# A change to a kernel

A Trainium2 kernel in raw Bass. Each change is traced through the code before it is run; then its result is given, and at the end why.

## The inputs

From the reference program:

~~~python
kernel_name = 'mk_adj_resnorm_d2_adj_r2_35a902'
_drawn_inputs = setup_inputs
def setup_inputs(seed: int=0):
    np.random.seed(seed)
    _w = jnp.asarray
    def _rec_inputs():
        import jax
        import jax.numpy as jnp
        _gk = jax.random.key(seed)
        x = 7.22e-05 + 1 * jax.random.normal(jax.random.fold_in(_gk, 1), (4096, 256), jnp.float32)
        _w = (1.0 + jnp.arange(4096, dtype=jnp.float32)) ** (-0.5)
        _w = _w / _w.mean()
        _pij = jnp.clip(0.00390625 * _w[:, None] * _w[None, :], 0.0, 1.0)
        _a = jax.random.uniform(jax.random.fold_in(_gk, 2), (4096, 4096)) < _pij
        _a = jnp.logical_or(_a, jnp.eye(4096, dtype=bool))
        _af = _a.astype(jnp.float32)
        _af = _af * jax.random.uniform(jax.random.fold_in(_gk, 3), (4096, 4096), jnp.float32, 0.05, 1)
        adj = _af
        return (x, adj)
    x, adj = _rec_inputs()
    def _L0_gnn_setup():
        import jax, jax.numpy as jnp
        import numpy as np
        N = 8192
        F_IN = 256
        F_OUT = 256
        key = jax.random.key(seed)
        k = jax.random.split(key, 6)
        h = jax.random.normal(k[0], (N, F_IN), dtype=jnp.float32)
        adj = jax.random.uniform(k[1], (N, N), dtype=jnp.float32)
        W_neigh = jax.random.normal(k[2], (F_OUT, F_IN), dtype=jnp.float32) * (1.0 / np.sqrt(F_IN))
        b_neigh = jax.random.normal(k[3], (F_OUT,), dtype=jnp.float32) * 0.01
        W_self = jax.random.normal(k[4], (F_OUT, F_IN), dtype=jnp.float32) * (1.0 / np.sqrt(F_IN))
        b_self = jax.random.normal(k[5], (F_OUT,), dtype=jnp.float32) * 0.01
        return {'h': h, 'adj': adj, 'W_neigh': W_neigh, 'b_neigh': b_neigh, 'W_self': W_self, 'b_self': b_self}
    _L0_gnn_all = _L0_gnn_setup()
    _L0_gnn_in = {k: v for k, v in _L0_gnn_all.items() if k in ('W_neigh', 'b_neigh', 'W_self', 'b_self')}
    del _L0_gnn_all
    def _L1_gnn_setup():
        import jax, jax.numpy as jnp
        import numpy as np
        N = 4096
        DIN = 256
        DOUT = 256
        key = jax.random.key(seed)
        k1, k2, k3 = jax.random.split(key, 3)
        x = jax.random.normal(k1, (N, DIN), dtype=jnp.float32)
        adj = jax.random.uniform(k2, (N, N), dtype=jnp.float32)
        W = jax.random.normal(k3, (DIN, DOUT), dtype=jnp.float32) * (1.0 / np.sqrt(DIN))
        b = jnp.zeros((DOUT,), dtype=jnp.float32)
        return {'x': x, 'adj': adj, 'W': W, 'b': b}
    _L1_gnn_all = _L1_gnn_setup()
    _L1_gnn_in = {k: v for k, v in _L1_gnn_all.items() if k in ('W', 'b')}
    del _L1_gnn_all
    return {'x': x, 'adj': adj, 'L0_gnn_W_neigh': _L0_gnn_in['W_neigh'], 'L0_gnn_b_neigh': _L0_gnn_in['b_neigh'], 'L0_gnn_W_self': _L0_gnn_in['W_self'], 'L0_gnn_b_self': _L0_gnn_in['b_self'], 'L1_gnn_W': _L1_gnn_in['W'], 'L1_gnn_b': _L1_gnn_in['b']}
def setup_inputs(seed=0):
    import zlib
    import numpy as np
    out = dict(_drawn_inputs(seed))
    spreads = {'L1_gnn_b': (0.0, 0.1)}
    factors = {'L0_gnn_b_neigh': 8.0, 'L0_gnn_b_self': 8.0}
    for name, (base, spread) in spreads.items():
        noise = np.random.default_rng([zlib.crc32(name.encode()), seed]).standard_normal(out[name].shape)
        drawn = base * np.exp(spread * noise) if base else spread * noise
        out[name] = jnp.asarray(drawn.astype(out[name].dtype))
    for name, factor in factors.items():
        out[name] = (out[name] * factor).astype(out[name].dtype)
    return out
~~~

## The kernel

This version passes the check below. Lines that stand in the diff are not repeated here, as marked.

~~~python
import numpy as np
import concourse.bass as bass
from concourse import mybir
from contextlib import ExitStack
N = 4096
F = 256
P = 128
FH = F // P
JT = N // P
IB = 512
NB = N // IB
TB = IB // P
UJ = 2
NU = JT // UJ
UW = UJ * IB
RING = 4
XC = 4
NXC = JT // XC
ZOWN = JT - TB
EPS_DEG = 1e-5
EPS_NORM = 1e-5
TINY = 1e-35
def build(nc, x_nat, xt_in, adj_in, wn_in, bn_in, ws_in, bs_in, w1_in, b1_in, out):
    f32 = mybir.dt.float32
    f32r = mybir.dt.float32r
    ALU = mybir.AluOpType
    ACT = mybir.ActivationFunctionType
    ctx = ExitStack()
    with ctx:
        def sb(name, shape, dt=f32):
            return ctx.enter_context(nc.sbuf_tensor(name, shape, dt))
        def sem(name):
            return ctx.enter_context(nc.semaphore(name))
        x1_dram = nc.dram_tensor("x1_scratch", [NB, TB, P, F], f32, kind="Internal").ap()
        xs = sb("xs", [P, JT, 2, F], f32r)
        zs = sb("zs", [P, ZOWN, 2, F], f32r)
        raw = sb("raw", [P, RING, UW])
        hi = sb("hi", [P, RING, UW], f32r)
        lo = sb("lo", [P, RING, UW], f32r)
        acc = sb("acc", [P, 2, UW])
        st_hi = sb("st_hi", [P, FH, IB], f32r)
# ... lines 42 to 48 stand in the diff
        bias0 = sb("bias0", [P, F])
        bias1 = sb("bias1", [P, F])
        bias_s = sb("bias_s", [P, F])
        ones = sb("ones", [P, 1])
        free_mark = sb("free_mark", [P, 1])
        root_in = sb("root_in", [P, 2 * TB])
        root = sb("root", [P, 2 * TB])
        inv_root = sb("inv_root", [P, 2 * TB])
        newton = sb("newton", [P, 2 * TB])
        rs = root_in[:, TB:2 * TB]
        rstd = inv_root[:, 0:TB]
        pos = sb("pos", [P, TB])
        rdeg = sb("rdeg", [P, TB])
        d_all = sb("d_all", [P, JT])
        d_cur = sb("d_cur", [P, TB])
        stats = sb("stats", [P, TB, 6])
        mv = sb("mv", [P, TB, 2])
        nmr = sb("nmr", [P, TB])
# ... lines 67 to 94 stand in the diff
            return zs[:, bass.ds(e * TB + t, 1)]
        def moving_weight(layer, part, k):
            if layer == 0:
                return wn[:, part, k, :]
            return (w1_lo if part else w1_hi)[:, k, :]
        def stationary(layer, part, jt, f):
            if layer == 0:
                return xs[:, jt, part, f * P:(f + 1) * P]
            src = zs[:, jt] if jt < ZOWN else xs[:, jt - ZOWN]
            return src[:, part, f * P:(f + 1) * P]
        def layers(eng, one_block, last_epilogue):
            for layer in range(2):
                one_block(layer, 0, 0, None if layer == 0 else (0, NB - 1))
                with eng.Fori(1, NB - 1, 2) as b:
                    one_block(layer, b, 1, (layer, b - 1))
                    one_block(layer, b + 1, 0, (layer, b))
                one_block(layer, NB - 1, 1, (layer, NB - 2))
            last_epilogue((1, NB - 1))
        @block.sync
        def _(sp):
            def load_x(c):
                if c >= 2:
# ... lines 117 to 158 stand in the diff
            pool.memset(ones[:, :], 1.0).then_inc(ones_set, 1)
# ... lines 160 to 176 stand in the diff
                                       scale=rstd[:, t:t + 1]).then_inc(x1_ready, 1)
                    act.wait_ge(x1_ready, (n + 1) * TB)
                    if layer == 0:
# ... lines 180 to 320 stand in the diff
                            dve.tensor_copy(a, raw[:, slot(u), :]).then_inc(acc_done, 1)
# ... lines 322 to 396 stand in the diff
    from concourse.bass_utils import run_bass_kernel_spmd
    as_np = np.asarray
    x, adj = as_np(x), as_np(adj)
    def contraction_rows(w):
        return np.ascontiguousarray(w.reshape(FH, P, F).transpose(1, 0, 2))
    arrays = {
        "x_nat": np.ascontiguousarray(x.reshape(NB, TB, P, F).transpose(0, 2, 1, 3)),
        "xt": np.ascontiguousarray(x.T.reshape(FH, P, NB, IB).transpose(2, 1, 0, 3)),
        "adj_t": np.ascontiguousarray(adj.T.reshape(NU, UJ, P, NB, IB).transpose(3, 0, 2, 1, 4))
                   .reshape(NB, NU, P, UW),
        "wn": contraction_rows(as_np(L0_gnn_W_neigh).T),
        "bn": as_np(L0_gnn_b_neigh),
        "ws": contraction_rows(as_np(L0_gnn_W_self).T),
        "bs": as_np(L0_gnn_b_self),
        "w1": contraction_rows(as_np(L1_gnn_W)),
        "b1": as_np(L1_gnn_b),
    }
    nc = bacc.Bacc("TRN2", target_bir_lowering=False, num_devices=1)
    args = [nc.dram_tensor(name, a.shape, mybir.dt.from_np(a.dtype), kind="ExternalInput").ap()
            for name, a in arrays.items()]
    out = nc.dram_tensor("out", (NB, TB, P, F), mybir.dt.float32, kind="ExternalOutput").ap()
    build(nc, *args, out)
    r = run_bass_kernel_spmd(nc, [arrays], core_ids=[0])
    return r.results[0]["out"].reshape(N, F)
~~~

## The check

Each version is built for the chip and then run in the instruction-level simulator with its race detector on. The run must end, and the outputs must be finite and agree with the reference within bounds. A version can fail by a data race, a semaphore race, a deadlock, NaN or inf, wrong values, a read of memory that it has not written, or a refusal by the build. The simulator fills memory that was never written with NaN and refuses most reads of bytes that still belong to an earlier tile.

## Change 1, to the kernel above

~~~diff
--- before.py
+++ after.py
@@ -42,7 +42,7 @@
         st_lo = sb("st_lo", [P, FH, IB], f32r)
         xt = sb("xt_sb", [P, FH, IB])
         wn = sb("wn_sb", [P, 2, FH, F], f32r)
-        ws = sb("ws_sb", [P, FH, F])
+        ws = sb("ws_sb", [P, 2, FH, F], f32r)
         w1_hi, w1_lo = xs[:, TB], xs[:, TB + 1]
         res = sb("res", [P, TB, F])
         tt = sb("tt", [P, TB, F])
@@ -67,28 +67,33 @@
         ps_main = [ctx.enter_context(nc.psum_tensor(f"ps_main{i}", [P, FH, IB], f32)) for i in range(2)]
         ps_epi = ctx.enter_context(nc.psum_tensor("ps_epi", [P, TB, 2 * F], f32))
         raw_full = [sem(f"raw_full{s}") for s in range(RING)]
+        x_first_full, xh_first, xl_first = sem("x_first_full"), sem("xh_first"), sem("xl_first")
         x_full = [sem(f"x_full{s}") for s in range(2)]
-        wn_full, w1_full, ws_full, bias_full = sem("wn_full"), sem("w1_full"), sem("ws_full"), sem("bias_full")
+        wn_full, ws_full, w1_full, bias_full = sem("wn_full"), sem("ws_full"), sem("w1_full"), sem("bias_full")
         xt_full, res_full = sem("xt_full"), sem("res_full")
         tt_stored = sem("tt_stored")
         ones_set = sem("ones_set")
         xh_ready, xl_ready = sem("xh_ready"), sem("xl_ready")
         wh_ready, wl_ready = sem("wh_ready"), sem("wl_ready")
+        xth_ready, xtl_ready = sem("xth_ready"), sem("xtl_ready")
         h_ready, l_ready, acc_done = sem("h_ready"), sem("l_ready"), sem("acc_done")
         unit_done = sem("unit_done")
         sth_ready, stl_ready = sem("sth_ready"), sem("stl_ready")
         rs_summed, rs_copied = sem("rs_summed"), sem("rs_copied")
-        self_done, tile_done, tile_read = sem("self_done"), sem("tile_done"), sem("tile_read")
+        tile_done, tile_read = sem("tile_done"), sem("tile_read")
         root_ready, root_taken = sem("root_ready"), sem("root_taken")
         norm_ready = sem("norm_ready")
         d_ready = sem("d_ready")
         x1_ready, zh_ready, z_ready = sem("x1_ready"), sem("zh_ready"), sem("z_ready")
+        half_done, y_ready = sem("half_done"), sem("y_ready")
         dve_chain = sem("dve_chain")
         block = ctx.enter_context(nc.Block())
         def slot(u):
             return u % RING
         def is_last(e):
             return isinstance(e, int) and e == NB - 1
+        def is_first(b):
+            return isinstance(b, int) and b == 0
         def z_tile(t, e):
             if is_last(e):
                 return xs[:, t:t + 1]
@@ -117,42 +122,54 @@
                     sp.wait_ge(xl_ready, c - 1)
                 dst = (res, tt)[c % 2]
                 sp.dma_start(dst[:, :, :], x_nat[c]).then_inc(x_full[c % 2], 16)
-            def one_block(layer, b, parity, epi):
-                g0 = b * NU + layer * NB * NU
-                for u in range(NU):
-                    if not (epi is None and u < RING):
-                        sp.wait_ge(l_ready, g0 + (u - RING + 1))
-                        if layer == 0:
-                            sp.wait_ge(acc_done, g0 + (u - RING + 1))
-                        elif epi[0] == 0 and u == 0:
-                            sp.wait_ge(acc_done, NB * NU)
-                    sp.dma_start(raw[:, slot(u), :], adj_in[b, u]).then_inc(raw_full[slot(u)], 16)
-                    if epi is None:
-                        if u % 2 == 0:
-                            load_x(u // 2)
-                        if u == 3:
-                            sp.dma_start(xt[:, :, 0:F], wn_in).then_inc(wn_full, 16)
-                            sp.dma_start(ws[:, :, :], ws_in).then_inc(ws_full, 16)
-                            for dst, src in ((bias0, bn_in), (bias_s, bs_in), (bias1, b1_in)):
-                                sp.dma_start(dst[:, :], src.rearrange("(a n) -> a n", a=1).to_broadcast([P, F]))\
-                                  .then_inc(bias_full, 16)
-                    elif u == 2:
-                        load_epilogue(*epi)
-                    elif u == 9 and epi[0] == 0 and is_last(epi[1]):
-                        sp.wait_ge(self_done, NB)
-                        sp.dma_start(xt[:, :, 0:F], w1_in).then_inc(w1_full, 16)
-            def load_epilogue(layer, e):
-                if layer == 0:
-                    sp.wait_ge(wl_ready, 1)
-                    sp.dma_start(xt[:, :, :], xt_in[e]).then_inc(xt_full, 16)
-                    sp.wait_ge(xl_ready, NXC)
+            def load_x_first():
+                sp.dma_start(res[:, 0:UJ, :], x_nat[0, :, 0:UJ, :]).then_inc(x_first_full, 16)
+            def load_weights():
+                sp.dma_start(xt[:, :, 0:F], wn_in).then_inc(wn_full, 16)
+                sp.dma_start(xt[:, :, F:2 * F], ws_in).then_inc(ws_full, 16)
+                for dst, src in ((bias0, bn_in), (bias_s, bs_in), (bias1, b1_in)):
+                    sp.dma_start(dst[:, :], src.rearrange("(a n) -> a n", a=1).to_broadcast([P, F]))\
+                      .then_inc(bias_full, 16)
+            def load_xt(b, u):
+                if u != (6 if is_first(b) else 3):
+                    return
+                if is_first(b):
+                    sp.wait_ge(wl_ready, 2)
+                sp.dma_start(xt[:, :, :], xt_in[b]).then_inc(xt_full, 16)
+            def load_residual(layer, e):
                 if layer == 1:
                     sp.wait_ge(tt_stored, (NB + 1) * 16)
                 rows = x_nat[e] if layer == 0 else x1_dram[e].rearrange("t p f -> p t f")
                 sp.dma_start(res[:, :, :], rows).then_inc(res_full, 16)
+            def one_block(layer, b, parity, epi):
+                g0 = b * NU + layer * NB * NU
+                for u in range(NU):
+                    if epi is None and u == 0:
+                        load_x_first()
+                    if not (epi is None and u < RING):
+                        sp.wait_ge(l_ready, g0 + (u - RING + 1))
+                        if layer == 0 or (is_first(b) and u < RING):
+                            sp.wait_ge(acc_done, g0 + (u - RING + 1))
+                    sp.dma_start(raw[:, slot(u), :], adj_in[b, u]).then_inc(raw_full[slot(u)], 16)
+                    if layer == 0:
+                        load_xt(b, u)
+                    if epi is None:
+                        if u == 0:
+                            sp.dma_start(res[:, UJ:XC, :], x_nat[0, :, UJ:XC, :]).then_inc(x_full[0], 16)
+                        elif u % 2 == 1 and u < NU - 1:
+                            load_x((u + 1) // 2)
+                        if u == 2:
+                            load_weights()
+                    elif u == 2:
+                        load_residual(*epi)
+                        if layer == 1 and is_first(b):
+                            sp.dma_start(xt[:, :, 0:F], w1_in).then_inc(w1_full, 16)
             def last_epilogue(epi):
-                load_epilogue(*epi)
-                sp.wait_ge(tt_stored, (2 * NB + 1) * 16)
+                load_residual(*epi)
+                for t in range(TB // 2):
+                    sp.wait_ge(y_ready, t + 1)
+                    sp.dma_start(out[NB - 1, t], tt[:, t, :]).then_inc(tt_stored, 16)
+                sp.wait_ge(tt_stored, (2 * NB + TB) * 16)
             layers(sp, one_block, last_epilogue)
         @block.gpsimd
         def _(pool):
@@ -160,17 +177,22 @@
             pool.memset(free_mark[:, :], 0.0).then_inc(tt_stored, 16)
         @block.scalar
         def _(act):
-            def epilogue(layer, e, v):
+            def split_hi(dst, src):
+                return act.activation(dst, src, ACT.Copy)
+            def prologue(b, v):
+                if v == 9:
+                    act.wait_ge(xt_full, (b + 1) * 16)
+                    split_hi(st_hi[:, :, :], xt[:, :, :]).then_inc(xth_ready, 1)
+            def epilogue(layer, e, parity, v):
                 n = e + layer * NB
                 if v == 3:
                     act.wait_ge(unit_done, (n + 1) * NU)
-                    ps = ps_main[parity_of[0]]
-                    act.activation(st_hi[:, :, :], ps[:, :, :], ACT.Copy).then_inc(sth_ready, 1)
-                if v == 10:
+                    split_hi(st_hi[:, :, :], ps_main[parity][:, :, :]).then_inc(sth_ready, 1)
+                if v == 11:
                     act.wait_ge(root_ready, n + 1)
                     m = 2 * TB if layer == 0 else TB
                     act.activation(root[:, 0:m], root_in[:, 0:m], ACT.Sqrt).then_inc(root_taken, 1)
-                if v == 12:
+                if v == 13:
                     act.wait_ge(norm_ready, n + 1)
                     for t in range(TB):
                         act.activation(tt[:, t, :], tt[:, t, :], ACT.Identity, bias=nmr[:, t:t + 1],
@@ -180,141 +202,206 @@
                         for t in range(TB):
                             act.activation(z_tile(t, e)[:, 0, 0, :], tt[:, t, :], ACT.Copy,
                                            scale=d_cur[:, t:t + 1]).then_inc(zh_ready, 1)
-                        act.dma_start(x1_dram[e].rearrange("t p f -> p t f"), tt[:, :, :]).then_inc(tt_stored, 16)
-                    else:
-                        act.dma_start(out[e].rearrange("t p f -> p t f"), tt[:, :, :]).then_inc(tt_stored, 16)
-            parity_of = [0]
+                    dst = (x1_dram if layer == 0 else out)[e]
+                    act.dma_start(dst.rearrange("t p f -> p t f"), tt[:, :, :]).then_inc(tt_stored, 16)
             def one_block(layer, b, parity, epi):
-                parity_of[0] = 1 - parity
                 g0 = b * NU + layer * NB * NU
                 k0 = b * (NU // RING) + layer * NB * (NU // RING)
                 for u in range(NU):
                     if epi is None:
-                        if u % 2 == 0:
+                        if u == 0:
+                            act.wait_ge(x_first_full, 16)
+                            split_hi(xs[:, 0:UJ, 0, :], res[:, 0:UJ, :]).then_inc(xh_first, 1)
+                        elif u % 2 == 1:
                             c = u // 2
+                            at = slice(c * XC if c else UJ, (c + 1) * XC)
+                            rows = slice(0 if c else UJ, XC)
                             act.wait_ge(x_full[c % 2], 16 * (c // 2 + 1))
-                            act.activation(xs[:, c * XC:(c + 1) * XC, 0, :], (res, tt)[c % 2][:, :, :],
-                                           ACT.Copy).then_inc(xh_ready, 1)
+                            split_hi(xs[:, at, 0, :], (res, tt)[c % 2][:, rows, :]).then_inc(xh_ready, 1)
                         if u == 5:
                             act.wait_ge(wn_full, 16)
-                            act.activation(wn[:, 0], xt[:, :, 0:F], ACT.Copy).then_inc(wh_ready, 1)
+                            split_hi(wn[:, 0], xt[:, :, 0:F]).then_inc(wh_ready, 1)
+                            act.wait_ge(ws_full, 16)
+                            split_hi(ws[:, 0], xt[:, :, F:2 * F]).then_inc(wh_ready, 1)
                     else:
-                        epilogue(*epi, u)
-                        if epi[0] == 0 and is_last(epi[1]) and u == 11:
+                        epilogue(*epi, 1 - parity, u)
+                        if layer == 1 and is_first(b) and u == 6:
                             act.wait_ge(w1_full, 16)
-                            act.activation(w1_hi, xt[:, :, 0:F], ACT.Copy).then_inc(wh_ready, 1)
+                            split_hi(w1_hi, xt[:, :, 0:F]).then_inc(wh_ready, 1)
+                    if layer == 0:
+                        prologue(b, u)
                     act.wait_ge(raw_full[slot(u)], (k0 + (u // RING + 1)) * 16)
                     if not (epi is None and u < RING):
                         act.wait_ge(unit_done, g0 + (u - RING + 1))
-                    act.activation(hi[:, slot(u), :], raw[:, slot(u), :], ACT.Copy).then_inc(h_ready, 1)
+                    split_hi(hi[:, slot(u), :], raw[:, slot(u), :]).then_inc(h_ready, 1)
             def last_epilogue(epi):
-                parity_of[0] = 1
-                for v in range(NU):
-                    epilogue(*epi, v)
+                for f in range(FH):
+                    act.wait_ge(half_done, f + 1)
+                    split_hi(st_hi[:, f, :], ps_main[1][:, f, :]).then_inc(sth_ready, 1)
+                act.wait_ge(root_ready, 2 * NB)
+                act.activation(root[:, 0:TB], root_in[:, 0:TB], ACT.Sqrt).then_inc(root_taken, 1)
+                act.wait_ge(norm_ready, 2 * NB)
+                for t in range(TB // 2, TB):
+                    act.activation(tt[:, t, :], tt[:, t, :], ACT.Identity, bias=nmr[:, t:t + 1],
+                                   scale=rstd[:, t:t + 1]).then_inc(x1_ready, 1)
+                for i, t in enumerate(range(TB // 2, TB)):
+                    act.wait_ge(x1_ready, (2 * NB - 1) * TB + i + 1)
+                    act.dma_start(out[NB - 1, t], tt[:, t, :]).then_inc(tt_stored, 16)
             layers(act, one_block, last_epilogue)
-        LINKS = (3 + 3 * TB + 5, 1 + 2 * TB + 5)
+        LINKS = (4 + 3 * TB + 5, 1 + 2 * TB + 5)
         @block.vector
         def _(dve):
-            parity_of = [0]
             links = [0, 0]
             def link(ins):
                 links[0] += 1
-                ins.then_inc(dve_chain, 1)
+                return ins.then_inc(dve_chain, 1)
+            def linked():
                 dve.wait_ge(dve_chain, links[1] + links[0])
-            def epilogue(layer, e, v):
-                n = e + layer * NB
-                if v == 0:
-                    links[0] = 0
-                links[1] = e * LINKS[layer] + (NB * LINKS[0] if layer else 0)
-                if v == 3:
-                    dve.wait_ge(sth_ready, n + 1)
-                    ps = ps_main[parity_of[0]]
-                    dve.tensor_tensor(st_lo[:, :, :], ps[:, :, :], st_hi[:, :, :].bitcast(f32),
-                                      ALU.subtract).then_inc(stl_ready, 1)
-                if v == 4 and layer == 0:
+            def split_lo(dst, src, hi_part):
+                return dve.tensor_tensor(dst, src, hi_part.bitcast(f32), ALU.subtract)
+            def prologue(b, v, p):
+                if (v, p) == (9, 1):
+                    dve.wait_ge(xth_ready, b + 1)
+                    split_lo(st_lo[:, :, :], xt[:, :, :], st_hi[:, :, :]).then_inc(xtl_ready, 1)
+            def begin(layer, e):
+                links[0], links[1] = 0, e * LINKS[layer] + (NB * LINKS[0] if layer else 0)
+            def degrees(e, p):
+                if p == 0:
                     dve.wait_ge(rs_summed, e + 1)
                     link(dve.tensor_copy(rs, ps_epi[:, TB - 1, 0:TB]))
+                if p == 1:
+                    linked()
                     link(dve.tensor_scalar(rdeg[:, :], rs, EPS_DEG, None, ALU.add))
+                    dve.tensor_scalar(pos[:, :], rs, 0.0, None, ALU.is_gt).then_inc(rs_copied, 1)
+                if p == 2:
+                    linked()
                     link(dve.reciprocal(rdeg[:, :], rdeg[:, :]))
-                    dve.tensor_scalar(pos[:, :], rs, 0.0, None, ALU.is_gt).then_inc(rs_copied, 1)
-                    dve.tensor_scalar(rs, rs, TINY, None, ALU.max)
-                if v == 4 and layer == 1:
+                    link(dve.tensor_scalar(rs, rs, TINY, None, ALU.max))
+            def scale_product(layer, n, t):
+                dve.wait_ge(tile_done, n * TB + (t + 1))
+                if t == 0:
+                    dve.wait_ge(tt_stored, (n + 1) * 16)
+                    linked()
+                ins = dve.scalar_tensor_tensor(
+                    out=tt[:, t, :], in0=ps_epi[:, t, 0:F], scalar=(rdeg, d_cur)[layer][:, t:t + 1],
+                    in1=(bias0, bias1)[layer][:, :], op0=ALU.mult, op1=ALU.add)
+                if layer == 0:
+                    link(ins)
+                else:
+                    ins.then_inc(tile_read, 1)
+            def add_self(n, t):
+                linked()
+                dve.tensor_tensor(tt[:, t, :], ps_epi[:, t, F:2 * F], tt[:, t, :], ALU.add)\
+                   .then_inc(tile_read, 1)
+            def add_residual(n, t):
+                if t == 0:
+                    dve.wait_ge(res_full, (n + 1) * 16)
+                dve.wait_ge(tile_read, n * TB + (t + 1))
+                link(dve.scalar_tensor_tensor(out=tt[:, t, :], in0=tt[:, t, :], scalar=0.0, in1=res[:, t, :],
+                                              op0=ALU.max, op1=ALU.add))
+            def take_stats(t):
+                linked()
+                link(dve.bn_stats(stats[:, t, :], tt[:, t, :]))
+            def aggregate(ts):
+                for t in ts:
+                    last = dve.bn_aggr(mv[:, t, :], stats[:, t, :])
+                link(last)
+            def root_argument():
+                linked()
+                dve.tensor_scalar(root_in[:, 0:TB], mv[:, :, 1], EPS_NORM, None, ALU.add).then_inc(root_ready, 1)
+            def newton_step(layer, n, step):
+                m = 2 * TB if layer == 0 else TB
+                r, q, a = inv_root[:, 0:m], newton[:, 0:m], root_in[:, 0:m]
+                if step == 0:
+                    dve.wait_ge(root_taken, n + 1)
+                    link(dve.reciprocal(r, root[:, 0:m]))
+                if step == 1:
+                    linked()
+                    link(dve.scalar_tensor_tensor(out=q, in0=a, scalar=-0.5, in1=r, op0=ALU.mult, op1=ALU.mult))
+                if step == 2:
+                    linked()
+                    link(dve.tensor_tensor(q, q, r, ALU.mult))
+                if step == 3:
+                    linked()
+                    link(dve.scalar_tensor_tensor(out=r, in0=q, scalar=1.5, in1=r, op0=ALU.add, op1=ALU.mult))
+            def norm_scales(layer, e):
+                linked()
+                if layer == 0:
+                    r_sum = inv_root[:, TB:2 * TB]
+                    dve.tensor_tensor(d_cur[:, :], r_sum, pos[:, :], ALU.mult).then_inc(d_ready, 1)
+                    dve.tensor_tensor(d_all[:, bass.ds(e * TB, TB)], r_sum, pos[:, :], ALU.mult)
+                dve.scalar_tensor_tensor(out=nmr[:, :], in0=mv[:, :, 0], scalar=-1.0, in1=rstd,
+                                         op0=ALU.mult, op1=ALU.mult).then_inc(norm_ready, 1)
+            def z_lo(n, e, t):
+                dve.wait_ge(zh_ready, n * TB + (t + 1))
+                z = z_tile(t, e)
+                dve.scalar_tensor_tensor(out=z[:, 0, 1, :], in0=tt[:, t, :], scalar=d_cur[:, t:t + 1],
+                                         in1=z[:, 0, 0, :].bitcast(f32), op0=ALU.mult,
+                                         op1=ALU.subtract).then_inc(z_ready, 1)
+            def epilogue(layer, e, parity, v, p):
+                n = e + layer * NB
+                if (v, p) == (0, 0):
+                    begin(layer, e)
+                if (v, p) == (3, 0):
+                    dve.wait_ge(sth_ready, n + 1)
+                    split_lo(st_lo[:, :, :], ps_main[parity][:, :, :], st_hi[:, :, :]).then_inc(stl_ready, 1)
+                if v == 4 and layer == 0:
+                    degrees(e, p)
+                if (v, p) == (4, 0) and layer == 1:
                     link(dve.tensor_copy(d_cur[:, :], d_all[:, bass.ds(e * TB, TB)]))
                 if 5 <= v < 5 + TB:
-                    t = v - 5
-                    dve.wait_ge(tile_done, n * TB + (t + 1))
-                    if t == 0:
-                        dve.wait_ge(tt_stored, (n + 1) * 16)
-                    row, prod = tt[:, t, :], ps_epi[:, t]
+                    if p == 0:
+                        scale_product(layer, n, v - 5)
+                    if p == 1 and layer == 0:
+                        add_self(n, v - 5)
+                    if p == 2:
+                        add_residual(n, v - 5)
+                if 6 <= v < 6 + TB and p == 1:
+                    take_stats(v - 6)
+                if (v, p) == (5 + TB, 2):
+                    linked()
+                    aggregate(range(TB))
+                if (v, p) == (10, 1):
+                    root_argument()
+                if (v, p) in ((11, 1), (11, 2), (12, 0), (12, 1)):
+                    newton_step(layer, n, 2 * (v - 11) + p - (1 if v == 11 else 0))
+                if (v, p) == (12, 2):
+                    norm_scales(layer, e)
+                if v >= 14 and p in (0, 2) and layer == 0:
+                    z_lo(n, e, 2 * (v - 14) + p // 2)
+            def one_block(layer, b, parity, epi):
+                g0 = b * NU + layer * NB * NU
+                def place(u, p):
+                    if epi is not None:
+                        epilogue(*epi, 1 - parity, u, p)
                     if layer == 0:
-                        link(dve.scalar_tensor_tensor(out=row, in0=prod[:, 0:F], scalar=rdeg[:, t:t + 1],
-                                                      in1=bias0[:, :], op0=ALU.mult, op1=ALU.add))
-                        dve.tensor_tensor(row, prod[:, F:2 * F], row, ALU.add).then_inc(tile_read, 1)
-                        dve.wait_ge(tile_read, n * TB + (t + 1))
-                    else:
-                        dve.scalar_tensor_tensor(out=row, in0=prod[:, 0:F], scalar=d_cur[:, t:t + 1],
-                                                 in1=bias1[:, :], op0=ALU.mult, op1=ALU.add)\
-                           .then_inc(tile_read, 1)
-                        dve.wait_ge(tile_read, n * TB + (t + 1))
-                    if t == 0:
-                        dve.wait_ge(res_full, (n + 1) * 16)
-                    link(dve.scalar_tensor_tensor(out=row, in0=row, scalar=0.0, in1=res[:, t, :],
-                                                  op0=ALU.max, op1=ALU.add))
-                    link(dve.bn_stats(stats[:, t, :], row))
-                if v == 9:
-                    for t in range(TB):
-                        last = dve.bn_aggr(mv[:, t, :], stats[:, t, :])
-                    link(last)
-                    dve.tensor_scalar(root_in[:, 0:TB], mv[:, :, 1], EPS_NORM, None, ALU.add)\
-                       .then_inc(root_ready, 1)
-                if v == 10:
-                    m = 2 * TB if layer == 0 else TB
-                    dve.wait_ge(root_taken, n + 1)
-                    r, q, a = inv_root[:, 0:m], newton[:, 0:m], root_in[:, 0:m]
-                    link(dve.reciprocal(r, root[:, 0:m]))
-                    link(dve.scalar_tensor_tensor(out=q, in0=a, scalar=-0.5, in1=r, op0=ALU.mult, op1=ALU.mult))
-                    link(dve.tensor_tensor(q, q, r, ALU.mult))
-                    link(dve.scalar_tensor_tensor(out=r, in0=q, scalar=1.5, in1=r, op0=ALU.add, op1=ALU.mult))
-                    if layer == 0:
-                        r_sum = inv_root[:, TB:2 * TB]
-                        dve.tensor_tensor(d_cur[:, :], r_sum, pos[:, :], ALU.mult).then_inc(d_ready, 1)
-                        dve.tensor_tensor(d_all[:, bass.ds(e * TB, TB)], r_sum, pos[:, :], ALU.mult)
-                    dve.scalar_tensor_tensor(out=nmr[:, :], in0=mv[:, :, 0], scalar=-1.0, in1=rstd,
-                                             op0=ALU.mult, op1=ALU.mult).then_inc(norm_ready, 1)
-                if v == 13 and layer == 0:
-                    for t in range(TB):
-                        dve.wait_ge(zh_ready, n * TB + (t + 1))
-                        z = z_tile(t, e)
-                        dve.scalar_tensor_tensor(out=z[:, 0, 1, :], in0=tt[:, t, :], scalar=d_cur[:, t:t + 1],
-                                                 in1=z[:, 0, 0, :].bitcast(f32), op0=ALU.mult,
-                                                 op1=ALU.subtract).then_inc(z_ready, 1)
-            def one_block(layer, b, parity, epi):
-                parity_of[0] = 1 - parity
-                g0 = b * NU + layer * NB * NU
+                        prologue(b, u, p)
                 for u in range(NU):
                     if epi is None:
-                        if u % 2 == 0:
+                        if u == 0:
+                            dve.wait_ge(xh_first, 1)
+                            split_lo(xs[:, 0:UJ, 1, :], res[:, 0:UJ, :], xs[:, 0:UJ, 0, :]).then_inc(xl_first, 1)
+                        elif u % 2 == 1:
                             c = u // 2
+                            at = slice(c * XC if c else UJ, (c + 1) * XC)
+                            rows = slice(0 if c else UJ, XC)
                             dve.wait_ge(xh_ready, c + 1)
-                            at = slice(c * XC, (c + 1) * XC)
-                            dve.tensor_tensor(xs[:, at, 1, :], (res, tt)[c % 2][:, :, :],
-                                              xs[:, at, 0, :].bitcast(f32), ALU.subtract).then_inc(xl_ready, 1)
+                            split_lo(xs[:, at, 1, :], (res, tt)[c % 2][:, rows, :], xs[:, at, 0, :])\
+                                .then_inc(xl_ready, 1)
                         if u == 5:
-                            dve.wait_ge(wh_ready, 1)
-                            dve.tensor_tensor(wn[:, 1], xt[:, :, 0:F], wn[:, 0].bitcast(f32),
-                                              ALU.subtract).then_inc(wl_ready, 1)
+                            for i, (w, cols) in enumerate(((wn, slice(0, F)), (ws, slice(F, 2 * F)))):
+                                dve.wait_ge(wh_ready, i + 1)
+                                split_lo(w[:, 1], xt[:, :, cols], w[:, 0]).then_inc(wl_ready, 1)
                         if u == 7:
                             dve.wait_ge(bias_full, 48)
                             dve.tensor_tensor(bias0[:, :], bias0[:, :], bias_s[:, :], ALU.add)
-                    else:
-                        epilogue(*epi, u)
-                        if epi[0] == 0 and is_last(epi[1]) and u == 11:
-                            dve.wait_ge(wh_ready, 2)
-                            dve.tensor_tensor(w1_lo, xt[:, :, 0:F], w1_hi.bitcast(f32),
-                                              ALU.subtract).then_inc(wl_ready, 1)
+                    elif layer == 1 and is_first(b) and u == 6:
+                        dve.wait_ge(wh_ready, 3)
+                        split_lo(w1_lo, xt[:, :, 0:F], w1_hi).then_inc(wl_ready, 1)
+                    place(u, 0)
                     dve.wait_ge(h_ready, g0 + (u + 1))
-                    dve.tensor_tensor(lo[:, slot(u), :], raw[:, slot(u), :], hi[:, slot(u), :].bitcast(f32),
-                                      ALU.subtract).then_inc(l_ready, 1)
+                    split_lo(lo[:, slot(u), :], raw[:, slot(u), :], hi[:, slot(u), :]).then_inc(l_ready, 1)
+                    place(u, 1)
                     if layer == 0:
                         a = acc[:, parity, :]
                         if u == 0:
@@ -322,75 +409,102 @@
                         else:
                             dve.wait_ge(acc_done, g0 + u)
                             dve.tensor_tensor(a, a, raw[:, slot(u), :], ALU.add).then_inc(acc_done, 1)
+                    place(u, 2)
+                assert epi is None or links[0] == LINKS[epi[0]], links
             def last_epilogue(epi):
-                parity_of[0] = 1
-                for v in range(NU):
-                    epilogue(*epi, v)
+                layer, e = epi
+                n = e + layer * NB
+                begin(layer, e)
+                link(dve.tensor_copy(d_cur[:, :], d_all[:, e * TB:(e + 1) * TB]))
+                for f in range(FH):
+                    dve.wait_ge(sth_ready, n + 1 + f)
+                    split_lo(st_lo[:, f, :], ps_main[1][:, f, :], st_hi[:, f, :]).then_inc(stl_ready, 1)
+                for t in range(TB):
+                    scale_product(layer, n, t)
+                    add_residual(n, t)
+                    take_stats(t)
+                linked()
+                aggregate(range(TB))
+                root_argument()
+                for step in range(4):
+                    newton_step(layer, n, step)
+                norm_scales(layer, e)
+                dve.wait_ge(norm_ready, 2 * NB)
+                for t in range(TB // 2):
+                    dve.tensor_scalar(tt[:, t, :], tt[:, t, :], rstd[:, t:t + 1], nmr[:, t:t + 1],
+                                      ALU.mult, ALU.add).then_inc(y_ready, 1)
             layers(dve, one_block, last_epilogue)
         @block.tensor
         def _(pe):
-            def epilogue(layer, e, u):
+            def product(ps, rows, weight):
+                passes = [(st_hi, 0), (st_hi, 1), (st_lo, 0)]
+                for k in range(FH):
+                    for q, (st, part) in enumerate(passes):
+                        last = pe.matmul(ps, st[:, k, rows], weight(part, k),
+                                         start=(k == 0 and q == 0), stop=(k == FH - 1 and q == 2))
+                return last
+            def prologue(b, u):
+                if 9 <= u < 9 + TB:
+                    t = u - 9
+                    if t == 0:
+                        pe.wait_ge(wl_ready, 2)
+                        pe.wait_ge(xtl_ready, b + 1)
+                    product(ps_epi[:, t, F:2 * F], slice(t * P, (t + 1) * P), lambda part, k: ws[:, part, k, :])
+            def epilogue(layer, e, parity, u):
                 n = e + layer * NB
-                par = parity_of[0]
                 if u == 0 and layer == 0:
                     pe.wait_ge(acc_done, (e + 1) * NU)
                     pe.wait_ge(ones_set, 1)
                     for t in range(TB):
                         for q in range(UJ):
                             at = q * IB + t * P
-                            last = pe.matmul(ps_epi[:, TB - 1, t:t + 1], acc[:, par, at:at + P], ones[:, :],
+                            last = pe.matmul(ps_epi[:, TB - 1, t:t + 1], acc[:, parity, at:at + P], ones[:, :],
                                              start=(q == 0), stop=(q == UJ - 1))
                     last.then_inc(rs_summed, 1)
                 if 1 <= u < 1 + TB:
                     t = u - 1
                     if t == 0:
                         pe.wait_ge(stl_ready, n + 1)
-                        if layer == 1:
-                            pe.wait_ge(wl_ready, 2)
-                        else:
-                            pe.wait_ge(wl_ready, 1)
-                            pe.wait_ge(ws_full, 16)
-                            pe.wait_ge(xt_full, (e + 1) * 16)
                     if t == TB - 1 and layer == 0:
                         pe.wait_ge(rs_copied, e + 1)
-                    rows = slice(t * P, (t + 1) * P)
-                    if layer == 0:
-                        for k in range(FH):
-                            last = pe.matmul(ps_epi[:, t, F:2 * F], xt[:, k, rows], ws[:, k, :],
-                                             start=(k == 0), stop=(k == FH - 1))
-                        if t == TB - 1:
-                            last.then_inc(self_done, 1)
-                    passes = [(st_hi, 0), (st_hi, 1), (st_lo, 0)]
-                    for k in range(FH):
-                        for q, (st, part) in enumerate(passes):
-                            last = pe.matmul(ps_epi[:, t, 0:F], st[:, k, rows], moving_weight(layer, part, k),
-                                             start=(k == 0 and q == 0), stop=(k == FH - 1 and q == 2))
-                    last.then_inc(tile_done, 1)
-            parity_of = [0]
+                    product(ps_epi[:, t, 0:F], slice(t * P, (t + 1) * P),
+                            lambda part, k: moving_weight(layer, part, k)).then_inc(tile_done, 1)
             def one_block(layer, b, parity, epi):
-                parity_of[0] = 1 - parity
                 g0 = b * NU + layer * NB * NU
                 ps = ps_main[parity]
                 for u in range(NU):
-                    if epi is None and u % 2 == 0:
-                        pe.wait_ge(xl_ready, u // 2 + 1)
+                    if epi is None:
+                        if u == 0:
+                            pe.wait_ge(xl_first, 1)
+                        elif u % 2 == 1 or u == 2:
+                            pe.wait_ge(xl_ready, (u + 1) // 2)
                     if layer == 1 and epi[0] == 0:
                         pe.wait_ge(z_ready, UJ * (u + 1))
+                    if layer == 1 and epi[0] == 1 and isinstance(epi[1], int) is False and u == 0:
+                        pe.wait_ge(wl_ready, 3)
                     pe.wait_ge(l_ready, g0 + (u + 1))
-                    for q in range(UJ):
+                    ends = layer == 1 and is_last(b) and u == NU - 1
+                    for f, q in [(f, q) for f in range(FH) for q in range(UJ)]:
                         jt = u * UJ + q
                         cols = slice(q * IB, (q + 1) * IB)
-                        for f in range(FH):
-                            for i, (part, mov) in enumerate(((0, hi), (0, lo), (1, hi))):
-                                last = pe.matmul(ps[:, f, :], stationary(layer, part, jt, f), mov[:, slot(u), cols],
-                                                 start=(jt == 0 and i == 0), stop=(jt == JT - 1 and i == 2))
-                    last.then_inc(unit_done, 1)
+                        for i, (part, mov) in enumerate(((0, hi), (0, lo), (1, hi))):
+                            last = pe.matmul(ps[:, f, :], stationary(layer, part, jt, f), mov[:, slot(u), cols],
+                                             start=(jt == 0 and i == 0), stop=(jt == JT - 1 and i == 2))
+                        if ends and q == UJ - 1:
+                            last.then_inc(half_done, 1)
+                    if not ends:
+                        last.then_inc(unit_done, 1)
                     if epi is not None:
-                        epilogue(*epi, u)
+                        epilogue(*epi, 1 - parity, u)
+                    if layer == 0:
+                        prologue(b, u)
             def last_epilogue(epi):
-                parity_of[0] = 1
-                for u in range(NU):
-                    epilogue(*epi, u)
+                n = 2 * NB - 1
+                for t in range(TB):
+                    if t == 0:
+                        pe.wait_ge(stl_ready, n + FH)
+                    product(ps_epi[:, t, 0:F], slice(t * P, (t + 1) * P),
+                            lambda part, k: moving_weight(1, part, k)).then_inc(tile_done, 1)
             layers(pe, one_block, last_epilogue)
 def kernel(x, adj, L0_gnn_W_neigh, L0_gnn_b_neigh, L0_gnn_W_self, L0_gnn_b_self, L1_gnn_W, L1_gnn_b):
     import concourse.bacc as bacc
~~~

### Trace

1. The diff, in order.
- `ws` becomes `[P, 2, FH, F]` f32r.
- New semaphores: `x_first_full`, `xh_first`, `xl_first`, `xth_ready`, `xtl_ready`, `half_done`, `y_ready`. `self_done` goes.
- SP: the first x chunk is loaded in two halves, both weights go through `xt`, `load_xt` runs once per layer 0 block, and `load_residual` is split off.
- ACT: chunk splits move to u=0 and odd u, a `prologue` at v=9 writes `st_hi`, and the last epilogue is rewritten.
- DVE: the epilogue is spread over places p=0,1,2, `LINKS` is changed, and chunk splits move to odd u.
- PE: `product`, a `prologue` at u=9..12 into `ps_epi[:, t, F:2F]`, new chunk waits, f-outer matmul order, `half_done` on the last unit.

2. Space. In KiB per partition: xs 64, zs 56, raw+hi+lo 48, acc 8, st_hi+st_lo 8, xt 4, wn 4, ws 4, res 4, tt 4, biases 3. The sum is 207, or 211968 bytes. Small tensors: ones and free_mark 8, four root-sized ones 128, pos/rdeg/d_cur/nmr 64, d_all 128, stats 96, mv 32, so 456. Total 212424, against about 212,800. It fits. Padding the small ones to 32 bytes gives 212544, still under.

3. Link counts. Layer 0: `degrees` links copy, add, reciprocal and max (4); each tile links scale, residual and stats (12); aggregate plus three Newton operations and the reciprocal make 5. That is 21 = `4 + 3*TB + 5`. Layer 1: 1+8+5 = 14. Both agree with `LINKS`.

4. x chunks in block 0. With `XC = 4` and `UJ = 2`, chunk c covers jt 4c..4c+3, which are units 2c and 2c+1. ACT and DVE have `elif u % 2 == 1: c = u // 2`. So u=1 gives c=0 (jt 2,3), u=3 gives c=1 (jt 4..7), u=5 gives c=2, and u=15 gives c=7. Is chunk 1 in place when PE needs it? PE at u=2 has `jt = u * UJ + q` = 4, 5 and reads `xs[:, 4]` and `xs[:, 5]`.

5. PE's waits there: `elif u % 2 == 1 or u == 2: pe.wait_ge(xl_ready, (u + 1) // 2)`. At u=1 the value is 1. At u=2 it is (3)//2 = 1, which is chunk 0 alone. The other wait is `l_ready >= 3`, met by the DVE `lo` split of unit 2. DVE writes chunk 1's lo part in its u=3 iteration, after that increment. ACT writes chunk 1's hi part in its u=3 iteration; `h_ready` 3 came before it. Nothing therefore orders the writes of `xs[:, 4:8]` before PE's reads at u=2. At u=3 the wait is 2, one unit late.

6. A middle trip: u=4 (even, not 2) has no chunk wait, and reads jt 8, 9 of chunk 2, split at u=5. `l_ready >= 5` precedes that split. Last: u=14 reads jt 28, 29, while chunk 7 is split at u=15. The same hole occurs at every even unit from 2. The reverse order is not held either. DVE at u=3 does not wait for PE's unit 2, and ACT at u=3 has no `unit_done` wait because `epi is None and u < RING`. The accesses are unordered in both directions. If PE happens to be first it reads bytes never written; if it lags, the values are right but unordered.

7. `st_hi` reuse. ACT's prologue at v=9 writes all of `st_hi` after `xt_full` only. Which PE reads of the previous epilogue are covered? PE runs unit u, increments `unit_done`, then runs epilogue(u); tile t=3 is at u=4. ACT's latest wait, at u=8, is `unit_done >= g0 + 5`, met by unit 4's matmuls, ahead of tile 3's product. The wait for g0+6 stands after the prologue in u=9. Does `raw_full` for unit 8 help? SP waited for `l_ready` and `acc_done` g0+5, which DVE reaches at its u=4, while its `tile_done` wait for t=3 is at v=8. It does not. So from block 1 on, ACT's write of `st_hi` and PE's stationary reads of tile 3 are unordered too. DVE's `st_lo` write at (9, 1) follows its v=8 `tile_done` wait and is ordered.

8. `xt`. For b>0 SP loads it at u=3, after `l_ready >= g0`. DVE issued that last `lo` after its (9, 1) read, and VectorE's queue is strict FIFO. ACT's read came before `xth_ready`, which DVE waited for. For b=0 the load at u=6 waits for `wl_ready` 2, past both weight splits. w1's load in layer 1, u=2, follows `l_ready` 127, past the last prologue.

9. PSUM. The prologue writes bank t at u=9..12 after `xtl_ready`, which DVE raises after all four `add_self` reads at v=5..8. The row sums open a group in bank 3, columns 0:4. As the Trainium skill's PSUM page states, `first_mm` clears bits over the bank but not data, so the finished self product in columns F:2F survives.

10. w1 and z. w1 lands in `xs[:, 4:6]` in layer 1, u=6; layer 1's stationaries there use only xs 0..3. PE's `wl_ready` 3 wait at u=0 of the looped blocks precedes `moving_weight(1)`. z tiles 28 and 29 are finished by DVE at v=14, and PE's u=14 waits for `z_ready` 30. There is no cycle.

11. Last epilogue. `half_done` 1 follows bank f=0's last matmul, with f outermost. `stl_ready` reaches 15 + 2 = 17 = n + FH. `tt_stored` ends at 16·(1 + 15 + 4) = 16·20 = (2·8+4)·16. These counts close.

12. Weighing. Step 5 is met first: in block 0, unit 2, PE reads xs columns whose writers no wait orders before it. Step 7 is a second unordered pair, from block 1. Both lack ordering on every schedule, so the race detector should report a data race; a read of unwritten xs (NaN) is the rival face of the first. A hang or build refusal is unlikely.

Verdict before the run: it fails with a data race (chance of passing: 4 in 100).

### Result

The version failed with a data race.

~~~text
RaceCondition: Single-core race (core 0)
READ(xs) without proper synchronization with prior op WRITE(xs) which is Activation instruction #6, but this READ is only synchronized with Activation instructions through #5.
Prior Instruction I-858 : ACT Activation wait:S[x_full1]>=16 out=[dt.float32r@xs_set+2048:[[16384, 128], [512, 4], [1, 256]]] in=[dt.float32@tt_set:[[1024, 128], [1, 1024]], 0, 1, 0] func=ActivationFunctionType.Copy  update:S[xh_ready]++1
Current Instruction I-3042 :  PE Matmult wait:S[l_ready]>=3 out=[dt.float32@ps_main0_set:[[1024, 128], [1, 512]]] in=[dt.float32r@hi_set+2048:[[4096, 128], [1, 512]], dt.float32r@xs_set+2048:[[16384, 128], [1, 128]]] start_tensor_calc=False stop_tensor_calc=False tile_size=(128, 128) tile_position=(0, 0) 
~~~

## Trying a fix

Step 5 found it: the READ(xs) is unit 2's matmul, waiting `l_ready` 3 and `xl_ready` 1, and the WRITE(xs) on `x_full1` is chunk 1. A repair must make even units wait for their own chunk. Step 7's unordered `st_hi` write needs a `tile_done` wait.

~~~diff
--- before.py
+++ after.py
@@ -182,4 +182,6 @@
             def prologue(b, v):
                 if v == 9:
+                    if not is_first(b):
+                        act.wait_ge(tile_done, b * TB)
                     act.wait_ge(xt_full, (b + 1) * 16)
                     split_hi(st_hi[:, :, :], xt[:, :, :]).then_inc(xth_ready, 1)
@@ -477,6 +479,6 @@
                         if u == 0:
                             pe.wait_ge(xl_first, 1)
-                        elif u % 2 == 1 or u == 2:
-                            pe.wait_ge(xl_ready, (u + 1) // 2)
+                        elif u == 1 or u % 2 == 0:
+                            pe.wait_ge(xl_ready, u // 2 + 1)
                     if layer == 1 and epi[0] == 0:
                         pe.wait_ge(z_ready, UJ * (u + 1))
~~~

Unit 2 now waits for `xl_ready` 2 and unit 14 for 8; the DVE and ACT splits at u+1 stand before any wait on that PE unit, so no cycle arises. At v=9, `tile_done` b*TB is reached by PE's u=4, whose inputs come from earlier ACT iterations. It also orders DVE's read of `st_hi`. No space is added. The remaining risk is another race that the first one hid, among the many re-spread DVE places. Chance of passing: 85 in 100.

The patched version passed the check.

The run confirms that the two waits together leave nothing for the check to report; no run tested either alone, and the patched version was not run on a chip. The patch cures the fault. PE's unit 2 now waits for a split that DVE issues at u=3, after unit 2's `acc` add. Moving the ACT and DVE splits of each chunk c from 1 on to u=2c would order the `xs` reads too, since the `l_ready` increment that unit 2c awaits would then follow the split (not run); it would not order the `st_hi` write.

## Why change 1 failed

The deciding rule, from the Trainium skill's overview, is that engines run in parallel and synchronize only through semaphores. Before the change, ACT and DVE split chunk c at u=2c and PE waited for `u // 2 + 1` at every even u. `st_hi` was written only in the epilogue, behind `unit_done` for the whole block, so past every read of it. A chip is exposed: PE may read `xs` before it is written (not run).

The trace in hindsight. The forecast was right, and step 5 decided it. Step 6 extends the gap to every even unit up to 14, which the message does not show (not run). Step 7's second fault is not in the message either. The patched version adds `act.wait_ge(tile_done, b * TB)` before that write, so it no longer has it. The passing run fits the closed counts on space, links and the last epilogue, whose lines are unchanged.

To carry over. When a producer's chunk schedule moves to other loop trips, tabulate for each consumer trip the tiles read, the chunk they belong to and the semaphore value awaited. A wait on another stream made in the same trip covers only what its producer issued before the increment that the wait counts, and what the producer had itself waited for by then.
